# Reordering of the gate (z) and convolution (x) projections of each batch pair in the layer's five-bank PSUM ring

A Trainium2 kernel in raw Bass, reviewed for correctness before it was run.

## The reference

~~~python
import numpy as np
import jax
import jax.numpy as jnp
def _softmax(x, axis=-1):
    return jax.nn.softmax(x, axis=axis)
def _gelu(x):
    return jax.nn.gelu(x, approximate=True)
def _silu(x):
    return jax.nn.silu(x)
def _sigmoid(x):
    return jax.nn.sigmoid(x)
def _layernorm(x, axis=-1, eps=1e-05):
    m = jnp.mean(x, axis=axis, keepdims=True)
    v = jnp.var(x, axis=axis, keepdims=True)
    return (x - m) / jnp.sqrt(v + eps)
def _scatter_add(tgt, idx, src, axis=0):
    return tgt.at[idx].add(src)
def _segment_sum(src, seg, n):
    return jax.ops.segment_sum(src, seg, n)
kernel_name = 'mk_early_fusion_embed_d1_tok_img2048_r4_a52673'
def setup_inputs(seed: int=0):
    np.random.seed(seed)
    _w = jnp.asarray
    def _rec_inputs():
        import jax
        import jax.numpy as jnp
        _rk = jax.random.key(seed)
        x = -0.0043416 + 0.998921 * jax.random.normal(jax.random.fold_in(_rk, 1), (16, 64, 64, 2), jnp.float32)
        x_txt = jax.random.randint(jax.random.fold_in(_rk, 51), (16, 128), 0, 168, jnp.int32)
        return (x, x_txt)
    x, x_txt = _rec_inputs()
    def _L0_tok_setup():
        import jax, jax.numpy as jnp
        import numpy as np
        H, N, CH = (64, 64, 1)
        def _r2c(x):
            return x[..., 0] + 1j * x[..., 1]
        def _bilinear(dt, Ac, Bc):
            n = Ac.shape[-1]
            I = jnp.eye(n, dtype=Ac.dtype)
            half = (dt.astype(Ac.real.dtype) / 2)[:, None]
            A_back = I - half * Ac
            A_fwd = I + half * Ac
            dB = dt.astype(Ac.dtype) * jnp.linalg.solve(A_back, Bc[..., None])[..., 0]
            dA = jnp.linalg.solve(A_back, A_fwd)
            return (dA, dB)
        def _krylov(L, dA, dB):
            x = dB[..., None]
            A_ = dA
            while x.shape[-1] < L:
                x = jnp.concatenate([x, jnp.einsum('hnm,hml->hnl', A_, x)], axis=-1)
                A_ = A_ @ A_
            return x[..., :L]
        key = jax.random.key(seed)
        kA, kB, kC, kdt = jax.random.split(key, 4)
        M = jax.random.normal(kA, (H, N, N, 2), dtype=jnp.float32) / np.float32(np.sqrt(N))
        Mc = _r2c(M)
        Ac = 0.5 * (Mc - jnp.conjugate(jnp.swapaxes(Mc, -1, -2))) - 0.5 * jnp.eye(N, dtype=Mc.dtype)
        A = jnp.stack([Ac.real, Ac.imag], axis=-1)
        B = jax.random.normal(kB, (H, N, 2), dtype=jnp.float32)
        C = jax.random.normal(kC, (CH, H, N, 2), dtype=jnp.float32)
        log_dt = jax.random.uniform(kdt, (H, 1), dtype=jnp.float32, minval=np.float32(np.log(0.001)), maxval=np.float32(np.log(0.1)))
        return {'A': A, 'B': B, 'C': C, 'log_dt': log_dt, 'L': 512}
    _L0_tok_all = _L0_tok_setup()
    _L0_tok_in = {k: v for k, v in _L0_tok_all.items() if k in ('A', 'B', 'log_dt')}
    del _L0_tok_all
    def _L0_txt_setup():
        import jax, jax.numpy as jnp
        import numpy as np
        NUM_SLOTS = 168
        NUM_CATS = 512
        BATCH, SEQ = (128, 200)
        key = jax.random.key(seed)
        k1, k2 = jax.random.split(key)
        inputs_hour = jax.random.randint(k1, (BATCH, SEQ), 0, NUM_SLOTS)
        catid_time_matrix = jax.random.normal(k2, (NUM_SLOTS, NUM_CATS), dtype=jnp.float32)
        return {'inputs_hour': inputs_hour, 'catid_time_matrix': catid_time_matrix}
    _L0_txt_all = _L0_txt_setup()
    _L0_txt_in = {k: v for k, v in _L0_txt_all.items() if k in ('catid_time_matrix',)}
    del _L0_txt_all
    def _L0_attn_setup():
        import jax, jax.numpy as jnp
        import numpy as np
        D_MODEL = 512
        EXPAND = 2
        HEADDIM = 64
        D_STATE = 64
        D_CONV = 4
        D_INNER = EXPAND * D_MODEL
        NHEADS = D_INNER // HEADDIM
        NGROUPS = 1
        CONV_DIM = D_INNER + 2 * NGROUPS * D_STATE
        D_IN_PROJ = 2 * D_INNER + 2 * NGROUPS * D_STATE + NHEADS
        BATCH = 1
        SEQLEN = 256
        RMS_EPS = 1e-05
        key = jax.random.key(seed)
        ks = jax.random.split(key, 8)
        x = jax.random.normal(ks[0], (BATCH, SEQLEN, D_MODEL), jnp.float32)
        W_in = jax.random.normal(ks[1], (D_IN_PROJ, D_MODEL), jnp.float32) * 0.02
        conv_w = jax.random.normal(ks[2], (CONV_DIM, D_CONV), jnp.float32) * 0.2
        conv_b = jnp.zeros((CONV_DIM,), jnp.float32)
        dt_bias = jax.random.uniform(ks[3], (NHEADS,), jnp.float32, -6.0, -3.0)
        A_log = jnp.log(1.0 + 15.0 * jax.random.uniform(ks[4], (NHEADS,), jnp.float32))
        D = jnp.ones((NHEADS,), jnp.float32)
        norm_w = jnp.ones((D_INNER,), jnp.float32)
        W_out = jax.random.normal(ks[5], (D_MODEL, D_INNER), jnp.float32) * 0.02
        return {'x': x, 'W_in': W_in, 'conv_w': conv_w, 'conv_b': conv_b, 'dt_bias': dt_bias, 'A_log': A_log, 'D': D, 'norm_w': norm_w, 'W_out': W_out}
    _L0_attn_all = _L0_attn_setup()
    _L0_attn_in = {k: v for k, v in _L0_attn_all.items() if k in ('W_in', 'conv_w', 'conv_b', 'dt_bias', 'A_log', 'D', 'norm_w', 'W_out')}
    del _L0_attn_all
    def _L0_ffn_setup():
        import jax, jax.numpy as jnp
        import numpy as np
        NUM_EXPERTS = 32
        TOP_K = 8
        SELECT_TOP_K = 4
        THRESHOLD = 0.5
        HIDDEN = 512
        D_FF = 192
        def _moe_forward(hidden_states, gate_weight, gate_up_proj, down_proj, similarity):
            B, S_len, H = hidden_states.shape
            E, K, Ssel = (NUM_EXPERTS, TOP_K, SELECT_TOP_K)
            x = hidden_states.reshape(-1, H)
            router_logits = x @ gate_weight.T
            router_probs = jax.nn.softmax(router_logits.astype(jnp.float32), axis=-1).astype(router_logits.dtype)
            router_top_value, router_indices = jax.lax.top_k(router_probs, K)
            routing_weights = router_top_value / jnp.clip(jnp.sum(router_top_value, axis=-1, keepdims=True), 1e-12, None)
            sim = similarity.astype(jnp.float32)
            sim = sim.at[jnp.arange(E), jnp.arange(E)].set(1.0)
            prim = router_indices[:, :Ssel]
            sec = router_indices[:, Ssel:]
            sim_cand = sim[sec[:, :, None], prim[:, None, :]]
            best_sim = jnp.max(sim_cand, axis=-1)
            best_i = jnp.argmax(sim_cand, axis=-1)
            prim_rep = jnp.broadcast_to(prim[:, None, :], sim_cand.shape)
            best_primary = jnp.take_along_axis(prim_rep, best_i[..., None], axis=-1)[..., 0]
            new_sec = jnp.where(best_sim < THRESHOLD, sec, best_primary) if THRESHOLD > 0.0 else best_primary
            rerouted_indices = jnp.concatenate([prim, new_sec], axis=1)
            combine = jnp.sum(jax.nn.one_hot(rerouted_indices, E, dtype=routing_weights.dtype) * routing_weights[..., None], axis=1)
            def expert_step(y, params):
                wgu, wd, cw = params
                gu = x @ wgu.T
                g, u = jnp.split(gu, 2, axis=-1)
                h = jax.nn.silu(g) * u
                y = y + h @ wd.T * cw[:, None]
                return (y, None)
            y0 = jnp.zeros_like(x)
            y, _ = jax.lax.scan(expert_step, y0, (gate_up_proj, down_proj, combine.T))
            return y.reshape(B, S_len, H)
        key = jax.random.key(seed)
        ks = jax.random.split(key, 5)
        hidden_states = jax.random.normal(ks[0], (4, 512, HIDDEN), dtype=jnp.float32)
        gate_weight = jax.random.normal(ks[1], (NUM_EXPERTS, HIDDEN), dtype=jnp.float32) * 0.02
        gate_up_proj = jax.random.normal(ks[2], (NUM_EXPERTS, 2 * D_FF, HIDDEN), dtype=jnp.float32) * 0.02
        down_proj = jax.random.normal(ks[3], (NUM_EXPERTS, HIDDEN, D_FF), dtype=jnp.float32) * 0.02
        similarity = jax.random.uniform(ks[4], (NUM_EXPERTS, NUM_EXPERTS), dtype=jnp.float32)
        return {'hidden_states': hidden_states, 'gate_weight': gate_weight, 'gate_up_proj': gate_up_proj, 'down_proj': down_proj, 'similarity': similarity}
    _L0_ffn_all = _L0_ffn_setup()
    _L0_ffn_in = {k: v for k, v in _L0_ffn_all.items() if k in ('gate_weight', 'gate_up_proj', 'down_proj', 'similarity')}
    del _L0_ffn_all
    return {'x': x, 'x_txt': x_txt, 'L0_tok_A': _L0_tok_in['A'], 'L0_tok_B': _L0_tok_in['B'], 'L0_tok_log_dt': _L0_tok_in['log_dt'], 'L0_txt_catid_time_matrix': _L0_txt_in['catid_time_matrix'], 'L0_attn_W_in': _L0_attn_in['W_in'], 'L0_attn_conv_w': _L0_attn_in['conv_w'], 'L0_attn_conv_b': _L0_attn_in['conv_b'], 'L0_attn_dt_bias': _L0_attn_in['dt_bias'], 'L0_attn_A_log': _L0_attn_in['A_log'], 'L0_attn_D': _L0_attn_in['D'], 'L0_attn_norm_w': _L0_attn_in['norm_w'], 'L0_attn_W_out': _L0_attn_in['W_out'], 'L0_ffn_gate_weight': _L0_ffn_in['gate_weight'], 'L0_ffn_gate_up_proj': _L0_ffn_in['gate_up_proj'], 'L0_ffn_down_proj': _L0_ffn_in['down_proj'], 'L0_ffn_similarity': _L0_ffn_in['similarity']}
def reference(x, x_txt, L0_tok_A, L0_tok_B, L0_tok_log_dt, L0_txt_catid_time_matrix, L0_attn_W_in, L0_attn_conv_w, L0_attn_conv_b, L0_attn_dt_bias, L0_attn_A_log, L0_attn_D, L0_attn_norm_w, L0_attn_W_out, L0_ffn_gate_weight, L0_ffn_gate_up_proj, L0_ffn_down_proj, L0_ffn_similarity):
    import jax
    import jax.numpy as jnp
    def _L0_tok_ref(A, B, C, log_dt, L):
        import jax, jax.numpy as jnp
        import numpy as np
        H, N, CH = (64, 64, 1)
        def _r2c(x):
            return x[..., 0] + 1j * x[..., 1]
        def _bilinear(dt, Ac, Bc):
            n = Ac.shape[-1]
            I = jnp.eye(n, dtype=Ac.dtype)
            half = (dt.astype(Ac.real.dtype) / 2)[:, None]
            A_back = I - half * Ac
            A_fwd = I + half * Ac
            dB = dt.astype(Ac.dtype) * jnp.linalg.solve(A_back, Bc[..., None])[..., 0]
            dA = jnp.linalg.solve(A_back, A_fwd)
            return (dA, dB)
        def _krylov(L, dA, dB):
            x = dB[..., None]
            A_ = dA
            while x.shape[-1] < L:
                x = jnp.concatenate([x, jnp.einsum('hnm,hml->hnl', A_, x)], axis=-1)
                A_ = A_ @ A_
            return x[..., :L]
        Ac, Bc, Cc = (_r2c(A), _r2c(B), _r2c(C))
        dt = jnp.exp(log_dt)
        dA, dB = _bilinear(dt, Ac, Bc)
        x = _krylov(L, dA, dB)
        k = jnp.einsum('chn,hnl->chl', Cc, x).real.astype(jnp.float32)
        return k
    def _L0_txt_ref(inputs_hour, catid_time_matrix):
        import jax, jax.numpy as jnp
        import numpy as np
        NUM_SLOTS = 168
        NUM_CATS = 512
        BATCH, SEQ = (128, 200)
        probs = jax.nn.softmax(catid_time_matrix, axis=1)
        return probs[inputs_hour]
    def _L0_attn_ref(x, W_in, conv_w, conv_b, dt_bias, A_log, D, norm_w, W_out):
        import jax, jax.numpy as jnp
        import numpy as np
        D_MODEL = 512
        EXPAND = 2
        HEADDIM = 64
        D_STATE = 64
        D_CONV = 4
        D_INNER = EXPAND * D_MODEL
        NHEADS = D_INNER // HEADDIM
        NGROUPS = 1
        CONV_DIM = D_INNER + 2 * NGROUPS * D_STATE
        D_IN_PROJ = 2 * D_INNER + 2 * NGROUPS * D_STATE + NHEADS
        BATCH = 1
        SEQLEN = 256
        RMS_EPS = 1e-05
        B, T, _ = x.shape
        zxbcdt = jnp.einsum('btd,pd->btp', x, W_in)
        z = zxbcdt[..., :D_INNER]
        xBC = zxbcdt[..., D_INNER:D_INNER + CONV_DIM]
        dt = jax.nn.softplus(zxbcdt[..., D_INNER + CONV_DIM:] + dt_bias)
        xp = jnp.pad(xBC, ((0, 0), (D_CONV - 1, 0), (0, 0)))
        conv = conv_b + sum((xp[:, k:k + T, :] * conv_w[:, k] for k in range(D_CONV)))
        xBC = jax.nn.silu(conv)
        xh = xBC[..., :D_INNER].reshape(B, T, NHEADS, HEADDIM)
        Bm = xBC[..., D_INNER:D_INNER + D_STATE]
        Cm = xBC[..., D_INNER + D_STATE:]
        A = -jnp.exp(A_log)
        dA = jnp.exp(dt * A)
        def step(h, inp):
            dA_t, dt_t, B_t, x_t, C_t = inp
            h = h * dA_t[:, :, None, None] + jnp.einsum('bh,bn,bhp->bhpn', dt_t, B_t, x_t)
            y_t = jnp.einsum('bhpn,bn->bhp', h, C_t)
            return (h, y_t)
        h0 = jnp.zeros((B, NHEADS, HEADDIM, D_STATE), x.dtype)
        xs = (dA.transpose(1, 0, 2), dt.transpose(1, 0, 2), Bm.transpose(1, 0, 2), xh.transpose(1, 0, 2, 3), Cm.transpose(1, 0, 2))
        _, ys = jax.lax.scan(step, h0, xs)
        y = ys.transpose(1, 0, 2, 3) + D[None, None, :, None] * xh
        y = y.reshape(B, T, D_INNER)
        y = y * jax.nn.silu(z)
        y = y * jax.lax.rsqrt(jnp.mean(y * y, axis=-1, keepdims=True) + RMS_EPS) * norm_w
        return jnp.einsum('bti,di->btd', y, W_out)
    def _L0_ffn_ref(hidden_states, gate_weight, gate_up_proj, down_proj, similarity):
        import jax, jax.numpy as jnp
        import numpy as np
        NUM_EXPERTS = 32
        TOP_K = 8
        SELECT_TOP_K = 4
        THRESHOLD = 0.5
        HIDDEN = 512
        D_FF = 192
        def _moe_forward(hidden_states, gate_weight, gate_up_proj, down_proj, similarity):
            B, S_len, H = hidden_states.shape
            E, K, Ssel = (NUM_EXPERTS, TOP_K, SELECT_TOP_K)
            x = hidden_states.reshape(-1, H)
            router_logits = x @ gate_weight.T
            router_probs = jax.nn.softmax(router_logits.astype(jnp.float32), axis=-1).astype(router_logits.dtype)
            router_top_value, router_indices = jax.lax.top_k(router_probs, K)
            routing_weights = router_top_value / jnp.clip(jnp.sum(router_top_value, axis=-1, keepdims=True), 1e-12, None)
            sim = similarity.astype(jnp.float32)
            sim = sim.at[jnp.arange(E), jnp.arange(E)].set(1.0)
            prim = router_indices[:, :Ssel]
            sec = router_indices[:, Ssel:]
            sim_cand = sim[sec[:, :, None], prim[:, None, :]]
            best_sim = jnp.max(sim_cand, axis=-1)
            best_i = jnp.argmax(sim_cand, axis=-1)
            prim_rep = jnp.broadcast_to(prim[:, None, :], sim_cand.shape)
            best_primary = jnp.take_along_axis(prim_rep, best_i[..., None], axis=-1)[..., 0]
            new_sec = jnp.where(best_sim < THRESHOLD, sec, best_primary) if THRESHOLD > 0.0 else best_primary
            rerouted_indices = jnp.concatenate([prim, new_sec], axis=1)
            combine = jnp.sum(jax.nn.one_hot(rerouted_indices, E, dtype=routing_weights.dtype) * routing_weights[..., None], axis=1)
            def expert_step(y, params):
                wgu, wd, cw = params
                gu = x @ wgu.T
                g, u = jnp.split(gu, 2, axis=-1)
                h = jax.nn.silu(g) * u
                y = y + h @ wd.T * cw[:, None]
                return (y, None)
            y0 = jnp.zeros_like(x)
            y, _ = jax.lax.scan(expert_step, y0, (gate_up_proj, down_proj, combine.T))
            return y.reshape(B, S_len, H)
        return _moe_forward(hidden_states, gate_weight, gate_up_proj, down_proj, similarity)
    h = _L0_tok_ref(L0_tok_A, L0_tok_B, x, L0_tok_log_dt, 512)
    h = jnp.concatenate([h, _L0_txt_ref(x_txt, L0_txt_catid_time_matrix)], axis=1)
    h = h + _L0_attn_ref(_layernorm(h, axis=-1), L0_attn_W_in, L0_attn_conv_w, L0_attn_conv_b, L0_attn_dt_bias, L0_attn_A_log, L0_attn_D, L0_attn_norm_w, L0_attn_W_out)
    h = h + _L0_ffn_ref(_layernorm(h, axis=-1), L0_ffn_gate_weight, L0_ffn_gate_up_proj, L0_ffn_down_proj, L0_ffn_similarity)
    return h
_drawn_inputs = setup_inputs
def setup_inputs(seed=0):
    import zlib
    import numpy as np
    out = dict(_drawn_inputs(seed))
    spreads = {'L0_attn_conv_b': (0.0, 0.1), 'L0_attn_D': (1.0, 0.2), 'L0_attn_norm_w': (1.0, 0.2)}
    factors = {}
    for name, (base, spread) in spreads.items():
        noise = np.random.default_rng([zlib.crc32(name.encode()), seed]).standard_normal(out[name].shape)
        drawn = base * np.exp(spread * noise) if base else spread * noise
        out[name] = jnp.asarray(drawn.astype(out[name].dtype))
    for name, factor in factors.items():
        out[name] = (out[name] * factor).astype(out[name].dtype)
    return out
~~~

## The kernel before

This version passed the check below.

Parts that the change does not touch are left out, as marked.

~~~python
import concourse.bass as bass
from concourse import mybir
from contextlib import ExitStack
FP32 = mybir.dt.float32
BF16 = mybir.dt.bfloat16
I32 = mybir.dt.int32
U32 = mybir.dt.uint32
ALU = mybir.AluOpType
ACT = mybir.ActivationFunctionType
AX = mybir.AxisListType
P = 128
class Scope:
    def __init__(self, nc, ctx, tag):
        self.nc, self.ctx, self.tag = nc, ctx, tag
    def sb(self, name, shape, dt=FP32):
        return self.ctx.enter_context(self.nc.sbuf_tensor(f"{self.tag}_{name}", shape, dt))
    def bank(self, name, shape):
        return self.ctx.enter_context(self.nc.psum_tensor(f"{self.tag}_{name}", shape, FP32))
    def sem(self, name):
        return self.ctx.enter_context(self.nc.semaphore(f"{self.tag}_{name}"))
class Chain:
    def __init__(self, engine, sem):
# ... lines 23 to 27 left out
    def wait(self, n=None):
        self.engine.wait_ge(self.sem, self.n if n is None else n)
    def step(self, ins):
        self.mark(ins)
# ... lines 32 to 39 left out
TOK_H, TOK_N, TOK_C, TOK_L = 64, 64, 16, 512
GH = 4
GROUPS = 4
TOK_ITERS = TOK_H // (GH * GROUPS)
VCOLS = 128
UROWS = TOK_L // VCOLS
UCOLS = UROWS * TOK_C
R_SQ, R_F8, R_DA, R_POW, R_U0, R_U1, R_OUT = 0, 3, 4, 5, 12, 13, 14
ROUNDS = 15
TURNED = [0, 1, 2, R_DA] + list(range(R_POW, R_U0))
LAG = 2
# ... lines 51 to 76 left out
def build_tokens(nc, d_u, d_v, d_b, d_c, d_ldt, d_h1):
    with ExitStack() as ctx:
        s = Scope(nc, ctx, "tok")
        NHEAD = GROUPS * GH
# ... lines 81 to 122 left out
        with nc.Block() as block:
# ... lines 124 to 180 left out
            def _(pe):
                mm, tr = nc.tensor.matmul, nc.tensor.transpose
                pe.wait_ge(consts, 4)
                def products(it, r, g):
# ... lines 185 to 196 left out
                    elif r == R_U1:
                        pe.wait_ge(act_done[g], act_at(it, "u", R_U0))
                    else:
                        pe.wait_ge(act_done[g], act_at(it, "u", R_U1))
                        pe.wait_ge(v_ready[g], it + 1)
                    for h in range(GH):
# ... lines 203 to 217 left out
                        elif r == R_U1:
                            last = mm(ps[g][:, h, 0:2 * TOK_C], w[:, g, h, 0:P], uu[:, g, h, 0:2 * TOK_C], start=True, stop=True)
                        else:
                            last = mm(ps[g][0:UCOLS, h, 0:VCOLS], uu[:, g, h], vv[:, g, h], start=True, stop=True)
                    last.then_inc(pe_done[g], 1)
                def turn(it, r, g):
                    if r <= R_DA:
                        pe.wait_ge(dve_done[g], max(dve_at(it, "p", r), 0 if r == 0 else dve_at(it, "f", r)))
                    else:
                        pe.wait_ge(act_done[g], act_at(it, "z", r))
                    for h in range(GH):
# ... lines 229 to 269 left out
                            dve.wait_ge(out_done[g], 16 * it)
                        v.tensor_tensor(oo[:, g], ps[g][0:UCOLS, :, 0:VCOLS],
                                        hdt[0:UCOLS, h0:h0 + GH].unsqueeze(2).to_broadcast([UCOLS, GH, VCOLS]),
                                        ALU.mult).then_inc(dve_done[g], 1)
                def turned(it, r, g):
                    dve.wait_ge(pe_done[g], pe_at(it, "turn", r))
                    v.tensor_copy(pt[:, g], bank(g, 0, P)).then_inc(dve_done[g], 1)
                for n, (it, r, g) in enumerate(slots):
                    step(it, r, g)
                    if n >= LAG and R_POW <= slots[n - LAG][1] < R_U0:
                        turned(*slots[n - LAG])
            @block.scalar
            def _(act):
                act.wait_ge(params_in, 48)
                nc.scalar.activation(hdt[:], hdt[:], ACT.Exp).then_inc(hdt_done, 1)
                act.wait_ge(hdt_done, 1)
                nc.scalar.mul(hdt[:], hdt[:], 0.5).then_inc(hdt_done, 1)
                act.wait_ge(consts, 4)
                def step(it, r, g):
                    h0 = it * NHEAD + g * GH
                    if r == R_F8:
                        act.wait_ge(pe_done[g], pe_at(it, "mm", r))
                        nc.scalar.copy(pt[:, g], bank(g, 0, P)).then_inc(act_done[g], 1)
                    if R_POW <= r <= R_U0:
                        m = m_of(r)
                        act.wait_ge(pe_done[g], pe_at(it, "mm", r))
                        nc.scalar.copy(w[:, g, :, 0:P], bank(g, 0, P)).then_inc(act_done[g], 1)
                        n = m if r < R_U0 else 1
                        nc.scalar.copy(w[:, g, :, P + m:P + m + n], bank(g, P, P + n)).then_inc(act_done[g], 1)
                    if r == R_POW:
                        if it:
                            act.wait_ge(pe_done[g], pe_at(it - 1, "mm", R_OUT))
                        nc.scalar.activation(
                            uu[:, g, :, 0:TOK_C],
                            c_all[:, h0 * TOK_C:(h0 + GH) * TOK_C].rearrange("p (h c) -> p h c", c=TOK_C),
                            ACT.Copy, scale=sgn_c[:]).then_inc(act_done[g], 1)
                    if r == R_U0:
                        nc.scalar.copy(uu[:, g, :, TOK_C:2 * TOK_C], bank(g, P + 16, P + 16 + TOK_C)).then_inc(act_done[g], 1)
                    if r == R_U1:
                        act.wait_ge(pe_done[g], pe_at(it, "mm", r))
                        nc.scalar.copy(uu[:, g, :, 2 * TOK_C:4 * TOK_C], bank(g, 0, 2 * TOK_C)).then_inc(act_done[g], 1)
                def turned(it, r, g):
                    h0 = it * NHEAD + g * GH
                    act.wait_ge(pe_done[g], pe_at(it, "turn", r))
                    nc.scalar.copy(pt[:, g], bank(g, 0, P)).then_inc(act_done[g], 1)
                    if r == R_DA:
                        nc.scalar.copy(w[:, g, :, P:P + 1], b_all[:, h0:h0 + GH].unsqueeze(2)).then_inc(act_done[g], 1)
                for n, (it, r, g) in enumerate(slots):
                    step(it, r, g)
                    if n >= LAG and slots[n - LAG][1] in (0, 1, 2, R_DA):
                        turned(*slots[n - LAG])
D = 512
KD = D // P
SLOTS = 168
SEQ_TOK, SEQ_TXT = 64, 128
SEQ = SEQ_TOK + SEQ_TXT
BATCH = 16
D_IN = 1024
MI = D_IN // P
NH, HP, NS = 16, 64, 64
TAPS = 4
PAD = TAPS - 1
COL_Z, COL_X, COL_B = 0, D_IN, 2 * D_IN
COL_DT, COL_C = COL_B + NS, COL_B + NS + NH
PROJ = COL_C + NS
TB, TC = MI, MI + 1
EPS = 1e-5
E, TOPK, PRIM = 32, 8, 4
SEC = TOPK - PRIM
TOKENS = BATCH * SEQ
ROWS = TOKENS + P
XW = D + E
EXP_TILES = TOKENS // P
SLOT_COLS = E * EXP_TILES + 1
PAIRS = BATCH // 2
def row_chunks(n, size):
    return [(a, min(size, n - a)) for a in range(0, n, size)]
def build_table(nc, win, d_win, d_cat, d_ptab, d_ztab):
    parts = row_chunks(SLOTS, P)
    chunks = row_chunks(PROJ, D)
    with ExitStack() as ctx:
        s = Scope(nc, ctx, "tab")
        cat = s.sb("cat", [P, 2, D])
        ex = s.sb("ex", [P, 2, D])
        xn = s.sb("xn", [P, 2, D])
        xnt = s.sb("xnt", [P, KD, SLOTS])
        zt = s.sb("zt", [P, 2, PROJ])
        nmx = s.sb("nmx", [P, 2])
        sm = s.sb("sm", [P, 2])
        rs = s.sb("rs", [P, 2])
        st = s.sb("st", [P, 2, 6])
        mv = s.sb("mv", [P, 2, 2])
        ve = s.sb("ve", [P, 2])
        rstd = s.sb("rstd", [P, 2])
        mhalf = s.sb("mhalf", [P, 2])
        ident = s.sb("ident", [P, P])
        ps_t = s.bank("ps_t", [P, KD, P])
        ps_t2 = s.bank("ps_t2", [P, KD, P])
        ps_z = [s.bank(f"ps_z{n}", [P, D]) for n in range(4)]
        cat_in = s.sem("cat_in")
        win_in = s.sem("win_in")
        consts = s.sem("consts")
        nmx_done = s.sem("nmx_done")
        ex_done = s.sem("ex_done")
        ve_done = s.sem("ve_done")
        rstd_done = s.sem("rstd_done")
        xn_done = s.sem("xn_done")
        probs_done = s.sem("probs_done")
        t_done = s.sem("t_done")
        xnt_done = s.sem("xnt_done")
        z_done = s.sem("z_done")
        z_read = s.sem("z_read")
        stored = s.sem("stored")
        dve_own = s.sem("dve_own")
        with nc.Block() as block:
            @block.sync
            def _(sp):
                for n, (a, k) in enumerate(parts):
                    sp.dma_start(cat[0:k, n], d_cat[a:a + k, :]).then_inc(cat_in, 16)
                sp.dma_start(win[:], d_win.rearrange("(k p) n -> p k n", p=P)).then_inc(win_in, 16)
                for n, (a, k) in enumerate(parts):
                    sp.wait_ge(probs_done, n + 1)
                    sp.dma_start(d_ptab[a:a + k, :], ex[0:k, n]).then_inc(stored, 16)
                for n, (a, k) in enumerate(parts):
                    sp.wait_ge(z_read, (n + 1) * len(chunks))
                    sp.dma_start(d_ztab[a:a + k, :], zt[0:k, n]).then_inc(stored, 16)
                sp.wait_ge(stored, 64)
            @block.gpsimd
            def _(pool):
                nc.gpsimd.memset(ident[:], 0.0).then_inc(consts, 1)
                nc.gpsimd.memset(mhalf[:], -0.5).then_inc(consts, 1)
                pool.wait_ge(consts, 2)
                nc.gpsimd.affine_select(out=ident[:], in_=ident[:], compare_op=ALU.not_equal, fill=1.0,
                                        base=0, pattern=[[-1, P]], channel_multiplier=1).then_inc(consts, 1)
                for n, (a, k) in enumerate(parts):
                    pool.wait_ge(ve_done, n + 1)
                    nc.gpsimd.tensor_tensor(rstd[0:k, n:n + 1], ve[0:k, n:n + 1], mhalf[0:k, n:n + 1],
                                            ALU.pow).then_inc(rstd_done, 1)
            @block.scalar
            def _(act):
                for n, (a, k) in enumerate(parts):
                    act.wait_ge(nmx_done, n + 1)
                    nc.scalar.activation(ex[0:k, n], cat[0:k, n], ACT.Exp, bias=nmx[0:k, n:n + 1],
                                         accum_out=sm[0:k, n:n + 1]).then_inc(ex_done, 1)
                for n, (a, k) in enumerate(parts):
                    act.wait_ge(t_done, n + 1)
                    nc.scalar.copy(xnt[:, :, a:a + k], (ps_t, ps_t2)[n][:, :, 0:k]).then_inc(xnt_done, 1)
            @block.vector
            def _(dve):
                own = Chain(dve, dve_own)
                for n, (a, k) in enumerate(parts):
                    dve.wait_ge(cat_in, 32)
                    nc.vector.tensor_reduce(nmx[0:k, n:n + 1], cat[0:k, n], AX.X, ALU.max, negate=True).then_inc(nmx_done, 1)
                for n, (a, k) in enumerate(parts):
                    dve.wait_ge(ex_done, n + 1)
                    own.step(nc.vector.reciprocal(rs[0:k, n:n + 1], sm[0:k, n:n + 1]))
                    nc.vector.tensor_scalar(ex[0:k, n], ex[0:k, n], rs[0:k, n:n + 1], None, ALU.mult).then_inc(probs_done, 1)
                    dve.wait_ge(probs_done, n + 1)
                    own.step(nc.vector.bn_stats(st[0:k, n], ex[0:k, n]))
                    own.step(nc.vector.bn_aggr(mv[0:k, n], st[0:k, n]))
                    nc.vector.tensor_scalar(ve[0:k, n:n + 1], mv[0:k, n, 1:2], EPS, None, ALU.add).then_inc(ve_done, 1)
                    dve.wait_ge(rstd_done, n + 1)
                    nc.vector.tensor_scalar(xn[0:k, n], ex[0:k, n], mv[0:k, n, 0:1], rstd[0:k, n:n + 1],
                                            ALU.subtract, ALU.mult).then_inc(xn_done, 1)
                u = 0
                for n, (a, k) in enumerate(parts):
                    for c, w in chunks:
                        u += 1
                        dve.wait_ge(z_done, u)
                        nc.vector.tensor_copy(zt[0:k, n, c:c + w], ps_z[(u - 1) % 4][0:k, 0:w]).then_inc(z_read, 1)
            @block.tensor
            def _(pe):
                pe.wait_ge(consts, 3)
                for n, (a, k) in enumerate(parts):
                    pe.wait_ge(xn_done, n + 1)
                    for t in range(KD):
                        last = nc.tensor.transpose((ps_t, ps_t2)[n][:, t, 0:k], xn[0:k, n, t * P:(t + 1) * P], ident[0:k, 0:k])
                    last.then_inc(t_done, 1)
                pe.wait_ge(win_in, 16)
                u = 0
                for n, (a, k) in enumerate(parts):
                    pe.wait_ge(xnt_done, n + 1)
                    for c, w in chunks:
                        if u >= 4:
                            pe.wait_ge(z_read, u - 3)
                        for t in range(KD):
                            last = nc.tensor.matmul(ps_z[u % 4][0:k, 0:w], xnt[:, t, a:a + k], win[:, t, c:c + w],
                                                    start=t == 0, stop=t == KD - 1)
                        last.then_inc(z_done, 1)
                        u += 1
RING = 5
BC_TILES = [(COL_B, NS + NH, MI), (COL_C, NS, MI + 1)]
CONV_TILES = [TB, TC] + list(range(MI))
N_CONV = len(CONV_TILES)
BLK = SEQ_TOK
N_BLK = SEQ // BLK
S0 = P
S1 = SEQ - S0
N_XT = 6
N_Y = 2 * MI // 2
XZ_ORDER = [("x", k) for k in range(4)] + [(c, k + (4 if c == "x" else 0)) for k in range(4) for c in "zx"] + \
    [("z", k) for k in range(4, MI)]
def ring_order():
    order = []
    for i in range(-1, PAIRS):
        n = i + 1
        if n < PAIRS:
            order += [("bc", n, 0), ("bc", n, 1)]
        if i >= 0:
            order += [("y", i, k) for k in range(N_Y)]
        if n < PAIRS:
            order += [(c, n, k) for c, k in XZ_ORDER]
        if i >= 0:
            order += [("o", i, j) for j in range(N_BLK)]
        if n < PAIRS:
            order += [("xt", n, k) for k in range(N_XT)]
    return order
def build_layer(nc, win, macc, a):
    with ExitStack() as ctx:
        s = Scope(nc, ctx, "lay")
        wout = s.sb("wout", [P, MI, D])
        nw = s.sb("nw", [P, MI])
        gate = s.sb("gate", [P, KD, E])
        sim4 = s.sb("sim4", [P, P])
        cw = s.sb("cw", [P, N_CONV, TAPS])
        cb = s.sb("cb", [P, N_CONV])
        dcol = s.sb("dcol", [P, MI])
        dtb = s.sb("dtb", [NH, 1])
        ea = s.sb("ea", [NH, 1])
        txt = s.sb("txt", [P, BATCH], I32)
        hin = s.sb("hin", [P, D])
        mv1 = s.sb("mv1", [P, 2])
        ve1 = s.sb("ve1", [P, 1])
        rstd1 = s.sb("rstd1", [P, 1])
        hres = [s.sb(f"hres{n}", [P, N_BLK, D]) for n in range(2)]
        zt = s.sb("zt", [P, 2, PROJ])
        st1 = s.sb("st1", [P, 6])
        st = s.sb("st", [P, 6])
        mv = s.sb("mv", [P, N_BLK, 2])
        ve = s.sb("ve", [P, N_BLK])
        rstd = s.sb("rstd", [P, N_BLK])
        mhalf = s.sb("mhalf", [P, N_BLK])
        xnt = s.sb("xnt", [P, KD, P])
        zs = s.sb("zs", [P, MI, 2, SEQ])
        xa = s.sb("xa", [P, N_CONV, 2, SEQ])
        yb = s.sb("yb", [P, MI, N_BLK, 2, BLK])
        sq = s.sb("sq", [P, MI, N_BLK * 2 * BLK])
        dtr = s.sb("dtr", [NH, 2, SEQ])
        dtn = s.sb("dtn", [NH, 2, SEQ])
        ones = s.sb("ones", [P, SEQ])
        td_in = s.sb("td_in", [48, 2, SEQ])
        td_tail = s.sb("td_tail", [48, 2, S1])
        td = s.sb("td", [P, 3, 48])
        m0 = s.sb("m0", [P, 2, NH, SEQ])
        m1 = s.sb("m1", [P, NH, S1])
        gm = s.sb("gm", [P, 2, SEQ])
        gt = s.sb("gt", [P, S1])
        mask = s.sb("mask", [P, SEQ])
        mask_t = s.sb("mask_t", [P, S1])
        xdt = s.sb("xdt", [P, 3, D_IN])
        ident = s.sb("ident", [P, P])
        lower = s.sb("lower", [P, P], BF16)
        ones_b = s.sb("ones_b", [P, P], BF16)
        ssv = s.sb("ssv", [P, N_BLK])
        rr = s.sb("rr", [P, N_BLK])
        x2 = s.sb("x2", [P, N_BLK, XW])
        x2t = s.sb("x2t", [P, 2, KD, P])
        oht = s.sb("oht", [P, N_BLK, P])
        prod = s.sb("prod", [P, N_BLK * TOPK * E])
        iota_e = s.sb("iota_e", [P, E])
        lg = s.sb("lg", [P, 3, E])
        mx = s.sb("mx", [P, 3])
        sm = s.sb("sm", [P, 3])
        top = s.sb("top", [P, 3, TOPK])
        topi = s.sb("topi", [P, 3, TOPK], U32)
        topf = s.sb("topf", [P, 3, TOPK])
        wts = s.sb("wts", [P, 3, TOPK])
        oh = s.sb("oh", [P, 3, TOPK, E])
        sims = s.sb("sims", [P, 3, SEC, PRIM])
        best = s.sb("best", [P, 3, SEC])
        take = s.sb("take", [P, 3, SEC, PRIM])
        rem = s.sb("rem", [P, 3, SEC])
        on = s.sb("on", [P, 3, TOPK])
        moved = s.sb("moved", [P, 3, PRIM])
        mk = s.sb("mk", [P, 3, E], BF16)
        pos = s.sb("pos", [P, 3, E])
        posk = s.sb("posk", [P, 3, TOPK])
        posi = s.sb("posi", [P, 3, TOPK], I32)
        hif = s.sb("hif", [P, 3, TOPK])
        slotf = s.sb("slotf", [P, 3, TOPK])
        slot = s.sb("slot", [P, 3, TOPK], I32)
        tokf = s.sb("tokf", [P, 3])
        toki = s.sb("toki", [P, 3], I32)
        xtail = x2t[:].rearrange("p j k t -> p (j k t)").rearrange("p (m b t) -> p m b t", m=MI, b=2)
        simr = oht[:].rearrange("p j (k e) -> p j k e", e=E)
        dummy = m0[:].rearrange("p b h t -> p (b h t)")[:, 0:SLOT_COLS].bitcast(I32)
        zero = zt[:, 0, 0:XW]
        ring = [s.bank(f"ring{n}", [P, D]) for n in range(RING)]
        ps_tr = s.bank("ps_tr", [P, KD, P])
        ps_g = s.bank("ps_g", [P, D])
        ps_q = s.bank("ps_q", [P, D])
        g_main = ps_g[:, 0:2 * SEQ].rearrange("p (b t) -> p b t", b=2)
        g_tail = ps_g[:, 2 * SEQ:2 * SEQ + S1]
        ss_cols = ps_g[:, 2 * SEQ + S1:2 * SEQ + S1 + N_BLK]
        q_sim = ps_q[:, 0:3 * P].rearrange("p (j e) -> p j e", j=3)
        q_lg = ps_q[:, 3 * P:3 * P + 3 * E].rearrange("p (j e) -> p j e", j=3)
        par_in = s.sem("par_in")
        c_own = s.sem("c_own")
        consts = s.sem("consts")
        filled = s.sem("filled")
        w_done = s.sem("w_done")
        tok_in = s.sem("tok_in")
        res_in = [s.sem(f"res_in{n}") for n in range(2)]
        gat_z = s.sem("gat_z")
        gat_p = [s.sem(f"gat_p{n}") for n in range(2)]
        ve_done = s.sem("ve_done")
        rstd_done = s.sem("rstd_done")
        xn_done = s.sem("xn_done")
        tr_done = s.sem("tr_done")
        xnt_done = s.sem("xnt_done")
        ring_pe = s.sem("ring_pe")
        id_done = s.sem("id_done")
        dtr_done = s.sem("dtr_done")
        nax_done = s.sem("nax_done")
        sp_done = s.sem("sp_done")
        td_in_done = s.sem("td_in_done")
        cum_out = s.sem("cum_out")
        cum_in = s.sem("cum_in")
        td_tr = s.sem("td_tr")
        td_done = s.sem("td_done")
        conv_done = s.sem("conv_done")
        silu_done = s.sem("silu_done")
        tail_done = s.sem("tail_done")
        z_done = s.sem("z_done")
        g_done = s.sem("g_done")
        gm_done = s.sem("gm_done")
        e_done = s.sem("e_done")
        m_done = s.sem("m_done")
        xdt_done = s.sem("xdt_done")
        skip_done = s.sem("skip_done")
        y_done = s.sem("y_done")
        sq_done = s.sem("sq_done")
        tree_done = s.sem("tree_done")
        ss_done = s.sem("ss_done")
        ssv_done = s.sem("ssv_done")
        rr_done = s.sem("rr_done")
        res_done = s.sem("res_done")
        ve2_done = s.sem("ve2_done")
        rstd2_done = s.sem("rstd2_done")
        x2_done = s.sem("x2_done")
        x2tr_done = s.sem("x2tr_done")
        x2t_done = s.sem("x2t_done")
        lg_pe = s.sem("lg_pe")
        lgs_done = s.sem("lgs_done")
        lge_done = s.sem("lge_done")
        oh_done = s.sem("oh_done")
        oht_pe = s.sem("oht_pe")
        oht_done = s.sem("oht_done")
        sim_pe = s.sem("sim_pe")
        mk_done = s.sem("mk_done")
        pos_pe = s.sem("pos_pe")
        pos_done = s.sem("pos_done")
        macc_done = s.sem("macc_done")
        slot_done = s.sem("slot_done")
        listed = s.sem("listed")
        h_out = s.sem("h_out")
        x2_out = s.sem("x2_out")
        scat = s.sem("scat")
        dve_own = s.sem("dve_own")
        pool_own = s.sem("pool_own")
        act_own = s.sem("act_own")
        N_PAR = 13
        uses = ring_order()
        place = {use: u for u, use in enumerate(uses)}
        def made(kind, i, k):
            return place[kind, i, k] + 1
        def bank(kind, i, k):
            return ring[place[kind, i, k] % RING]
        def pairs(n):
            return 0 <= n < PAIRS
        with nc.Block() as block:
            @block.sync
            def _(sp):
                for dst, src in ((wout[:], a["wout"].rearrange("(m p) n -> p m n", p=P)),
                                 (nw[:], a["nw"]), (gate[:], a["gate"].rearrange("(k p) n -> p k n", p=P)),
                                 (cw[:], a["cw"]), (cb[:], a["cb"]), (dcol[:], a["dcol"]),
                                 (dtb[:], a["dtb"]), (ea[:], a["alog"]), (txt[:], a["txt"])):
                    sp.dma_start(dst, src).then_inc(par_in, 16)
                sp.wait_ge(c_own, 11)
                for j in range(SEC):
                    sp.dma_start(sim4[j * E:(j + 1) * E, j * E:(j + 1) * E], a["sim"]).then_inc(par_in, 16)
                def token_rows(i):
                    return bass.AP(a["h1"].tensor, i * (2 * TOK_H * VCOLS),
                                   [[VCOLS, P], [TOK_C * TOK_H * VCOLS, UROWS], [1, VCOLS]])
                def load_tokens(i):
                    sp.dma_start(hin[:].rearrange("p (i j) -> p i j", j=VCOLS), token_rows(i)).then_inc(tok_in, 16)
                def load_residual(i):
                    if i >= 2:
                        sp.wait_ge(h_out, (i - 1) * 96)
                        sp.wait_ge(x2_done, (i - 1) * 3)
                    sp.dma_start(hres[i % 2][:, 0].rearrange("p (i j) -> p i j", j=VCOLS), token_rows(i)).then_inc(res_in[i % 2], 16)
                def store(rows, sem, dst, i):
# ... lines 672 to 707 left out
            def _(pool):
# ... lines 709 to 747 left out
                def project_text(i):
                    if i:
                        pool.wait_ge(ring_pe, made("z", i - 1, MI - 1))
                    for h in range(2):
                        gather_rows(zt[:, h], "ztab", i, h, gat_z)
# ... lines 753 to 758 left out
                def gate_y(i, b):
                    pool.wait_ge(z_done, i * MI + MI)
                    pool.wait_ge(skip_done, i * N_Y + b * 4 + 4)
                    nc.gpsimd.tensor_tensor(yb[:, :, :, b], yb[:, :, :, b], zs[:, :, b].rearrange("p m (k i) -> p m k i", i=BLK),
# ... lines 763 to 817 left out
            def _(act):
# ... lines 819 to 824 left out
                def first_tap(i, kind, k, m):
                    src = halves(kind, i, k)
                    rows = P if m < MI else NS
                    if m == TB:
                        nc.scalar.copy(dtr[:], src[NS:NS + NH]).then_inc(dtr_done, 1)
                    nc.scalar.activation(xa[0:rows, m], src[0:rows], ACT.Identity, bias=cb[0:rows, m:m + 1],
                                         scale=cw[0:rows, m, TAPS - 1:TAPS]).then_inc(id_done, 1)
                def x_silu(i, c):
                    m = CONV_TILES[c]
                    rows = P if m < MI else NS
                    act.wait_ge(conv_done, i * N_CONV + c + 1)
                    nc.scalar.activation(xa[0:rows, m], xa[0:rows, m], ACT.Silu).then_inc(silu_done, 1)
# ... lines 837 to 849 left out
                for i in range(-1, PAIRS + 1):
# ... lines 851 to 859 left out
                    if pairs(r):
# ... lines 861 to 864 left out
                        nc.scalar.activation(lg[:], lg[:], ACT.Exp).then_inc(lge_done, 1)
                    for u, (kind, k) in enumerate(XZ_ORDER):
                        if pairs(n):
                            if kind == "x":
                                if k == 0 and pairs(i):
                                    act.wait_ge(skip_done, i * N_Y + N_Y)
                                first_tap(n, "x", k, k)
                            else:
                                if k == 0 and pairs(i):
                                    act.wait_ge(y_done, i * 2 + 2)
# ... lines 875 to 895 left out
            def _(pe):
# ... lines 897 to 899 left out
                def take_bank(kind, i, k):
                    u = place[kind, i, k] - RING
                    if u >= 0:
# ... lines 903 to 907 left out
                        elif was == "z":
                            pe.wait_ge(z_done, j * MI + q + 1)
                        elif was == "y":
                            pe.wait_ge(skip_done, j * N_Y + q + 1)
                        elif was == "o":
                            pe.wait_ge(res_done, j * 3 + q + 1)
                        else:
                            pe.wait_ge(xdt_done, j * N_XT + q + 1)
                    return bank(kind, i, k)
# ... lines 917 to 938 left out
                def routed_rows(k, j):
                    if j == 0:
                        if pairs(k + 2):
                            pe.wait_ge(xnt_done, k + 3)
                        elif k + 2 == PAIRS:
                            pe.wait_ge(td_done, PAIRS)
                    else:
                        pe.wait_ge(x2t_done, k * 3 + j)
                    pe.wait_ge(x2_done, k * 3 + j + 1)
# ... lines 948 to 978 left out
                def output(i, j):
                    out = take_bank("o", i, j)
                    if j == 0:
                        pe.wait_ge(y_done, i * 2 + 2)
                    for m in range(MI):
                        last = mm(out[:], yb[:, m, j].rearrange("p b i -> p (b i)"), wout[:, m], start=m == 0, stop=m == MI - 1)
                    last.then_inc(ring_pe, 1)
                def square_columns(i):
# ... lines 987 to 999 left out
                def x_transposes(i, k):
# ... lines 1001 to 1003 left out
                    for q in range(4):
                        m = half * 4 + q
                        src = xa[:, m, part, 0:S0] if part < 2 else xtail[:, m].rearrange("p b t -> p (b t)")
                        last = tr(out[:, q * P:(q + 1) * P], src, ident[:])
                    last.then_inc(ring_pe, 1)
                for i in range(-1, PAIRS + 1):
# ... lines 1010 to 1035 left out
                    if pairs(n):
# ... lines 1037 to 1042 left out
                        tr(flat[:, 96:144], td_tail[:].rearrange("c b t -> c (b t)"), ident[0:48, 0:48]).then_inc(td_tr, 1)
                    for u, (kind, k) in enumerate(XZ_ORDER):
                        if pairs(n):
                            project(n, kind, k, (COL_X if kind == "x" else COL_Z) + k * P, P)
                        if pairs(r):
                            if u == 7:
# ... lines 1049 to 1066 left out
            def _(dve):
# ... lines 1068 to 1070 left out
                dve.wait_ge(consts, 1)
                v.tensor_tensor(wout[:], wout[:], nw[:].unsqueeze(2).to_broadcast([P, MI, D]), ALU.mult).then_inc(w_done, 1)
                dve.wait_ge(w_done, 2)
                pk = prod[:].rearrange("p (j k e) -> p (j k) e", k=TOPK, e=E)
# ... lines 1075 to 1099 left out
                def conv(i, c):
                    m = CONV_TILES[c]
                    kind, k = ("bc", c) if c < 2 else ("x", c - 2)
                    rows = P if m < MI else NS
                    src = bank(kind, i, k)[0:rows, 0:2 * SEQ].rearrange("p (b t) -> p b t", b=2)
                    dve.wait_ge(id_done, i * N_CONV + c + 1)
                    for back in range(1, TAPS):
# ... lines 1107 to 1109 left out
                        if back < TAPS - 1:
                            own.step(ins)
                        else:
                            ins.then_inc(conv_done, 1)
                def skip(i, q):
# ... lines 1115 to 1280 left out
FF = 192
FH = FF // 2
ENTRIES = 256
F_COL, F_W, F_RING, F_CW, F_ADD = range(5)
FIELDS = 5
W_RING = 4
W_DMAS = 2
# ... lines 1288 to 1378 left out
def build_experts(nc, tab, thr, iters, a):
    with ExitStack() as ctx:
# ... lines 1381 to 1418 left out
        with nc.Block() as block:
# ... lines 1420 to 1487 left out
            def _(dve):
# ... lines 1489 to 1506 left out
                with dve.Fori(0, iters_r) as i:
                    for n in range(2):
# ... lines 1509 to 1517 left out
                        v.tensor_copy(ht[:], ps_ht[0:FH]).then_inc(ht_dve, 1)
                        dve.wait_ge(gathered[1 - n], i * 16 + (32 if n else 16))
                        weights(i * 2 + n + 2, 1 - n)
                        gather_index(i * 2 + n + 4, 1 - n)
# ... lines 1522 to 1526 left out
            def _(pe):
# ... lines 1528 to 1540 left out
                with pe.Fori(0, iters_r) as i:
                    for n in range(2):
# ... lines 1543 to 1548 left out
                        last.then_inc(up_pe, 1)
                        pe.wait_ge(gathered[1 - n], i * 16 + (32 if n else 16))
                        for t in range(KD):
                            last = tr(ps_xt[:, t], xg[1 - n][:, t * P:(t + 1) * P], ident[:])
# ... lines 1553 to 1559 left out
INPUTS = ("tok_u", "tok_v", "tok_b", "tok_c", "tok_ldt", "win", "cat", "wout", "nw", "gate", "cw", "cb", "dcol",
          "dtb", "alog", "txt", "sim", "wgu", "wd")
def build(nc, a):
    def scratch(name, shape, dt=FP32):
        a[name] = nc.dram_tensor(f"scratch_{name}", shape, dt, kind="Internal").ap()
# ... lines 1565 to 1572 left out
    with nc.sbuf_tensor("macc", [P, E], BF16) as macc:
        with nc.sbuf_tensor("win_sb", [P, KD, PROJ], FP32) as win:
            build_table(nc, win, a["win"], a["cat"], a["ptab"], a["ztab"])
            build_layer(nc, win, macc, a)
        with (nc.sbuf_tensor("tile_tab", [1, FIELDS, ENTRIES], I32) as tab, nc.sbuf_tensor("room", [1, E], I32) as thr,
              nc.sbuf_tensor("iters", [1, 1], I32) as iters):
            build_tile_table(nc, macc, tab, thr, iters, a["tab"])
            build_experts(nc, tab, thr, iters, a)
def kernel(**inputs):
# ... lines 1582 to 1594 left out
    cb = np.zeros((P, N_CONV), np.float32)
    cw[:, :MI] = conv_w[:D_IN].reshape(MI, P, TAPS).transpose(1, 0, 2)
    cb[:, :MI] = conv_b[:D_IN].reshape(MI, P).T
    for m, c0 in ((TB, D_IN), (TC, D_IN + NS)):
        cw[:NS, m] = conv_w[c0:c0 + NS]
        cb[:NS, m] = conv_b[c0:c0 + NS]
    arrays = {
# ... lines 1602 to 1605 left out
        "tok_ldt": np.tile(x["L0_tok_log_dt"].reshape(1, TOK_H), (P, 1)),
        "win": w_in.T,
        "cat": x["L0_txt_catid_time_matrix"],
        "wout": x["L0_attn_W_out"].T,
        "nw": x["L0_attn_norm_w"].reshape(MI, P).T,
        "gate": x["L0_ffn_gate_weight"].T,
        "cw": cw, "cb": cb,
        "dcol": np.repeat(x["L0_attn_D"], HP).reshape(MI, P).T,
        "dtb": x["L0_attn_dt_bias"].reshape(NH, 1),
        "alog": x["L0_attn_A_log"].reshape(NH, 1),
# ... lines 1616 to 1622 left out
    for name in INPUTS:
        v = np.ascontiguousarray(arrays[name])
        fed[f"in_{name}"] = v
        aps[name] = nc.dram_tensor(f"in_{name}", v.shape, mybir.dt.from_np(v.dtype), kind="ExternalInput").ap()
    aps["out"] = nc.dram_tensor("out_h", (ROWS, D), FP32, kind="ExternalOutput").ap()
# ... lines 1628 to 1631 left out
~~~

## The change

The layer projects eight z tiles and eight x tiles per batch pair through a five-bank PSUM ring. The change replaces the hand-interleaved order with a regular one: all z tiles first, then all x tiles. Placement, bank recycling and the loops of PE and ACT derive from `XZ_ORDER`, so the new order should reach PE, ACT and, through its banks, DVE together. The arithmetic of each tile is unchanged.

~~~diff
--- before.py
+++ after.py
@@ -466,10 +466,9 @@
 S0 = P
 S1 = SEQ - S0
 N_XT = 6
 N_Y = 2 * MI // 2
-XZ_ORDER = [("x", k) for k in range(4)] + [(c, k + (4 if c == "x" else 0)) for k in range(4) for c in "zx"] + \
-    [("z", k) for k in range(4, MI)]
+XZ_ORDER = [(c, k) for c in "zx" for k in range(MI)]
 def ring_order():
     order = []
     for i in range(-1, PAIRS):
         n = i + 1
~~~

## The check

The check is the build for the chip, then a run in the instruction-level simulator with its race detector on. The run must end, and the outputs must be finite and agree with the reference within bounds. The ways it can end:

A. it passes
B. a data race: two accesses to the same memory (SBUF, PSUM or DRAM) that nothing orders, a PSUM bank conflict among them
C. a semaphore race: a wait that different increments can meet, or an increment or clear that is not ordered with a wait and can change what the wait sees
D. deadlock or hang: instructions wait on each other for ever, whether the build finds the cycle, the simulator stops, or the run times out
E. NaN or inf turns up in an output or on the way
F. wrong values: finite, but they differ from the reference by more than the check allows
G. a read of memory that was never written or still holds another tile's data, or an access out of bounds
H. the build refuses the kernel: no space, an operand or instruction that the hardware rules do not allow, or a check of the builder such as low-precision accumulation
I. the chip stops the program with an error

## The review, before the run

The set of tiles is unchanged: z0 to z7 and x0 to x7, sixteen uses per pair. Shapes, columns and numerics are untouched. What changes is the meaning of "last tile" and of fixed loop positions.

**Ring banks.** `place`, `made` and `bank` are computed from `ring_order()`. `take_bank` looks up which use held the bank five places earlier and waits by its kind, for example `pe.wait_ge(z_done, j * MI + q + 1)`. After the change, o0, o1 and o2 inherit the banks of x3, x4 and x5, while xt0 and xt1 inherit those of x6 and x7. All of this follows from the table, so bank reuse looks safe.

**`zs` reuse.** ACT overwrites `zs` only after `act.wait_ge(y_done, i * 2 + 2)` at z0. That wait now comes at u=0 instead of u=4. `gate_y` needs `z_done` of the old pair and `skip_done`. The old order already required all skips at x0, at u=0, so neither seems to need a new x tile. This costs time but shows no cycle.

**`xa` reuse.** The wait `act.wait_ge(skip_done, i * N_Y + N_Y)` still sits at x0, before the first x overwrite. Tile order inside x is still 0 to 7, so `conv_done` and `id_done` counts match `CONV_TILES`.

**Fixed positions.** PE has `if u == 7:` for the routing of pair r. Projections 0 to 7 are now all z, evacuated by ACT alone. DVE has no x convolution ready before u=8. The placement of `x_silu` in ACT's loop is not shown. If it is tied to a z tile or a fixed u, ACT could wait on `conv_done` for a tile whose `first_tap` comes later in its own stream, and that would hang.

**`zt` reuse (least trusted).** Pool refills `zt` with gathered `ztab` rows for the next pair in `project_text`. Its guard is `pool.wait_ge(ring_pe, made("z", i - 1, MI - 1))`. `zt` is `[P, 2, PROJ]` and holds every projected column of the text rows, x columns included. PE's projections are therefore its readers, for x and z alike.

The guard was right when the order ended in z7. Its threshold is a literal ("z", 7) and does not come from the end of `XZ_ORDER`.

With numbers for pair 0: bc takes places 0 and 1.
- Old order: the sixteen tiles take places 2 to 17 and z7 is at 17. `made("z", 0, 7)` is 18, so all readers have finished.
- New order: z7 is at place 9 and the threshold is 10. x0 to x7 sit at 10 to 17 and complete at counts 11 to 18.

Pool may therefore launch the gathers for pair 1 into `zt[:, h]` while PE still has eight x projections of pair 0 to read from the same bytes. The guard's threshold falls short of x7's count by the same eight for every later pair.

**Other orderings that could cover the gap.** `gate_y(i)` depends on `y` tiles, which PE finishes before the new pair's z and x tiles, so it does not help. For i = -1 there is no output stage, and no `gate_y` either. A Pool power operation waiting on DVE work placed after the last convolution could order it by accident, but the visible code shows no such chain. The explicit guard suggests that the author needed this wait. `gat_z` orders the gather before the next reads, not after the old ones.

If the race were not reported, the x text columns of pair 0 could take rows of pair 1, which would give wrong values. The race detector should object before the comparison.

**Semaphores.** `ring_pe` still rises by one per use in PE program order, so no wait can be met by another engine's increments. No allocation or instruction form changes, so the build should accept it.

Chances: A 9%, B 69%, C 2%, D 13%, E 1%, F 3%, G 2%, H 0.5%, I 0.5%.

Forecast: B

## The result

The version failed with a data race.

~~~text
RaceCondition: Single-core race (core 0)
WRITE(lay_zt) without proper synchronization with prior op READ(lay_zt) which is PE instruction #1912, but this WRITE is only synchronized with PE instructions through #1907. The current op is SDMA packets on SWDGE queue 0 (qPoolDynamic) engines 0,1,2,3,4,5,6,7,8,9,10,11,12,13,14,15 (#4 on engine 0).
Prior Instruction I-6371 :  PE Matmult out=[dt.float32@lay_ring0_set+64:[[512, 128], [192, 2], [1, 64]]] in=[dt.float32@lay_ident_set:[[128, 128], [1, 128]], dt.float32@lay_zt_set+1024:[[4384, 128], [1, 128]]] start_tensor_calc=True stop_tensor_calc=True is_transpose=True tile_size=(128, 128) tile_position=(0, 0) 
Current Instruction I-4356 :  PL DMACopy out=[dt.float32@lay_zt_set:[[4384, 128], [1, 2192]]] in=[dt.float32@scratch_ztab_set:[[2192, 168], [1, 2192]], dt.int32@lay_txt_set+2:[[16, 128], [1, 1]], R[Pool_val_167_4354]] queue=qPoolDynamic mode=Copy oob_is_err=True cce_op=AluOpType.bypass single_packet=False ant_dge_precooked=False  update:S[lay_gat_z]+=16
~~~

## The repair

A later version passed the same check. Against the failing version:

~~~diff
--- before.py
+++ after.py
@@ -740,19 +740,19 @@
                 def gather_rows(dst, table, i, h, sem):
                     off = bass.IndirectOffsetOnAxis(ap=txt[:, i * 2 + h:i * 2 + h + 1], axis=0)
                     pool.indirect_dma_start(out=dst, out_offset=None, in_=a[table], in_offset=off,
                                             bounds_check=SLOTS - 1).then_inc(sem, 16)
                 def norm_tokens(i):
                     pool.wait_ge(ve_done, i + 1)
                     nc.gpsimd.tensor_tensor(rstd1[:], ve1[:], mhalf[:, 0:1], ALU.pow).then_inc(rstd_done, 1)
                 def project_text(i):
                     if i:
-                        pool.wait_ge(ring_pe, made("z", i - 1, MI - 1))
+                        pool.wait_ge(ring_pe, made("x", i - 1, MI - 1))
                     for h in range(2):
                         gather_rows(zt[:, h], "ztab", i, h, gat_z)
                 def text_rows(i):
                     if i >= 2:
                         pool.wait_ge(h_out, (i - 1) * 96)
                         pool.wait_ge(x2_done, (i - 1) * 3)
                     for h in range(2):
                         gather_rows(hres[i % 2][:, 1 + h], "ptab", i, h, gat_p[i % 2])
                 def gate_y(i, b):
~~~

## Why

**Fault.** Pool refills `zt` for pair `i` behind one guard, `pool.wait_ge(ring_pe, made("z", i - 1, MI - 1))`. `made` returns `place[kind, i, k] + 1`, so the guard means "PE has finished tile z7 of the previous pair". That covered every reader of `zt` only while z7 was the last entry of `XZ_ORDER`. The changed line `XZ_ORDER = [(c, k) for c in "zx" for k in range(MI)]` puts eight x tiles after z7, and the guard stayed as it was.

**Arithmetic for pair 0.** The two bc uses hold places 0 and 1.
- Old order: the sixteen entries hold places 2 to 17, with z7 at 17, so the wait is for 18.
- New order: z0 to z7 hold 2 to 9 and x0 to x7 hold 10 to 17. The wait is for 10, while x0 to x7 raise `ring_pe` to 11 through 18.

**The tool message fits this count.**
- The prior read is a transpose with input `lay_zt_set+1024:[[4384, 128], [1, 128]]`. A partition row of `zt` is 2 × 2192 = 4384 elements, and `COL_X` is 1024, so this is half 0, tile x0.
- Its output is in `lay_ring0_set`. Pair 0's x0 is at place 10, and 10 % 5 = 0. Pair 1's x0 is at place 42, and each later pair adds 35, so every later x0 falls in bank 2. The read therefore belongs to pair 0.
- The write takes its indices from `lay_txt_set+2`, which is column `i * 2 + h` with i = 1 and h = 0. It is pair 1's first gather, and it fills columns 0 to 2191 of half 0, x0's columns included.
- The write is ordered after PE only "through #1907", and the read is #1912. If z7 ends at #1907, four matmuls over `KD` = 4 before the transpose would give 1912. The body of `project` is left out, so this last step is inferred.

No other wait carries the order, since the detector found the DMA synchronized only up to #1907.

**Repair.** The single changed line waits for `made("x", i - 1, MI - 1)`, which is 18 for pair 0. That increment follows all of x0 to x7 in PE's program order, and the bc and z tiles come earlier still. One wait precedes both gathers, so half 1 is covered as well. This is a cure: it adds the missing order and hides nothing. The new `XZ_ORDER` remains and the later version passes, so the new order itself is sound under this check.

The repaired guard is still a literal tied to the order. Under the old order x7 would sit at place 13, the wait would be for 14, and z4 to z7 would be uncovered (not run).

**Not settled.** The result prints one report. It does not show whether the values would have been wrong, nor how the later pairs would have behaved. By `ring_order` the guard's count alone is short by the same eight for them.

## On a chip

Yes, it can do harm: the gather may replace pair 0's text rows in `zt` with pair 1's before PE has transposed the x columns, giving finite but wrong convolution inputs. This rests on the code and on the Trainium skill's big-picture architecture page, which says that engines run independently, are ordered only by semaphores, and that unsynchronized access to the same memory is a real hazard. Whether the DMA would land early enough in practice is not shown.

## The review in hindsight

The review was right in both letter and place. The deciding step was to ask what the literal ("z", 7) in the guard stood for: "Its threshold is a literal ("z", 7) and does not come from the end of `XZ_ORDER`." It also took the readers of `zt` from its shape `[P, 2, PROJ]` and set the threshold of 10 against the x tiles' counts of 11 to 18. The tool named the same buffer, the same pair of engines and the first x tile.

The 13% left on a hang came from the hidden position of `x_silu`. The later version keeps the new order and passes, which closes that point.

One small inaccuracy is in the ring paragraph. The statement that o0 to o2 take the banks of x3 to x5 holds for pairs 1 to 7 only. In pair 0 no o use stands between the x tiles and the xt tiles, so xt0 takes x3's bank. The conclusion there does not change, because `take_bank` reads the table.

## What to carry to other kernels

When a change reorders a schedule, look for every wait that names one particular item as a stand-in for "the last one". Tables derived from the schedule follow the change; such a literal does not. For each buffer that is refilled, list all its readers in the new order and check, for each engine that reads it, that a wait's count is at least the count of that engine's last reader. A completion wait on one item does not cover what the same engine issues after it, and where completions can come out of order, as with DMAs, it need not cover what was issued before it.
